# A change to a kernel

A Trainium2 kernel in raw Bass. Each change is traced through the code before it is run; then its result is given, and at the end why.

## The inputs

From the reference program:

~~~python
kernel_name = 'mk_seq_postln_d1_jaxref_r8_1ad984'
_drawn_inputs = setup_inputs
def setup_inputs(seed: int=0):
    np.random.seed(seed)
    _w = jnp.asarray
    def _L0_attn_setup():
        import jax, jax.numpy as jnp
        import numpy as np
        D_MODEL = 256
        N_HEADS = 32
        N_KV_HEADS = 8
        HEAD_DIM = D_MODEL // N_HEADS
        ROPE_BASE = 10000.0
        def _rope_cos_sin(seq_len, dtype):
            inv_freq = 1.0 / ROPE_BASE ** (jnp.arange(0, HEAD_DIM, 2, dtype=jnp.float32) / HEAD_DIM)
            t = jnp.arange(seq_len, dtype=jnp.float32)
            freqs = jnp.einsum('i,j->ij', t, inv_freq)
            emb = jnp.concatenate([freqs, freqs], axis=-1)
            return (jnp.cos(emb).astype(dtype), jnp.sin(emb).astype(dtype))
        def _rotate_half(x):
            x1, x2 = (x[..., :HEAD_DIM // 2], x[..., HEAD_DIM // 2:])
            return jnp.concatenate([-x2, x1], axis=-1)
        key = jax.random.key(seed)
        ks = jax.random.split(key, 5)
        B, S = (1, 256)
        x = jax.random.normal(ks[0], (B, S, D_MODEL), dtype=jnp.float32)
        sc = 1.0 / np.sqrt(D_MODEL)
        Wq = jax.random.normal(ks[1], (D_MODEL, D_MODEL), dtype=jnp.float32) * sc
        Wk = jax.random.normal(ks[2], (N_KV_HEADS * HEAD_DIM, D_MODEL), dtype=jnp.float32) * sc
        Wv = jax.random.normal(ks[3], (N_KV_HEADS * HEAD_DIM, D_MODEL), dtype=jnp.float32) * sc
        Wo = jax.random.normal(ks[4], (D_MODEL, D_MODEL), dtype=jnp.float32) * sc
        return {'x': x, 'Wq': Wq, 'Wk': Wk, 'Wv': Wv, 'Wo': Wo}
    _L0_attn_in = _L0_attn_setup()
    def _L0_ffn_setup():
        import jax, jax.numpy as jnp
        import numpy as np
        def _sparsify_2to4(h):
            B, S, I = h.shape
            g = h.reshape(B, S, I // 4, 4)
            a = jnp.abs(g)
            _, idx = jax.lax.top_k(a, 2)
            pos = jnp.arange(4)
            mask = (pos == idx[..., 0:1]) | (pos == idx[..., 1:2])
            return (g * mask.astype(g.dtype)).reshape(B, S, I)
        key = jax.random.key(seed)
        k1, k2, k3, k4 = jax.random.split(key, 4)
        B, S, H, I = (4, 256, 256, 1024)
        x = jax.random.normal(k1, (B, S, H), dtype=jnp.float32)
        w_gate = jax.random.normal(k2, (H, I), dtype=jnp.float32) / np.sqrt(H)
        w_up = jax.random.normal(k3, (H, I), dtype=jnp.float32) / np.sqrt(H)
        w_down = jax.random.normal(k4, (I, H), dtype=jnp.float32) / np.sqrt(I)
        return {'x': x, 'w_gate': w_gate, 'w_up': w_up, 'w_down': w_down}
    _L0_ffn_in = _L0_ffn_setup()
    _d = {'L0_attn_x': _L0_attn_in['x'], 'L0_attn_Wq': _L0_attn_in['Wq'], 'L0_attn_Wk': _L0_attn_in['Wk'], 'L0_attn_Wv': _L0_attn_in['Wv'], 'L0_attn_Wo': _L0_attn_in['Wo'], 'L0_ffn_w_gate': _L0_ffn_in['w_gate'], 'L0_ffn_w_up': _L0_ffn_in['w_up'], 'L0_ffn_w_down': _L0_ffn_in['w_down']}
    _x0 = _d['L0_attn_x']
    _d['L0_attn_x'] = jax.random.normal(jax.random.fold_in(jax.random.key(seed), 1), (8, 512, 256), dtype=_x0.dtype)
    del _x0
    return _d
def setup_inputs(seed=0):
    import zlib
    import numpy as np
    out = dict(_drawn_inputs(seed))
    spreads = {}
    factors = {}
    for name, (base, spread) in spreads.items():
        noise = np.random.default_rng([zlib.crc32(name.encode()), seed]).standard_normal(out[name].shape)
        drawn = base * np.exp(spread * noise) if base else spread * noise
        out[name] = jnp.asarray(drawn.astype(out[name].dtype))
    for name, factor in factors.items():
        out[name] = (out[name] * factor).astype(out[name].dtype)
    return out
~~~

## The kernel

This version passes the check below. Parts that the changes do not touch are left out, as marked.

~~~python
from contextlib import ExitStack
import numpy as np
import concourse.bass as bass
from concourse import mybir
F32 = mybir.dt.float32
BF16 = mybir.dt.bfloat16
F32R = mybir.dt.float32r
ALU = mybir.AluOpType
ACT = mybir.ActivationFunctionType
AX = mybir.AxisListType
P = 128
B, S, D = 8, 512, 256
H, KV, HD = 32, 8, 8
I = 1024
TT = S // P
KC = D // P
QK = (H + KV) * HD
QKV = QK + KV * HD
GROUPS = H // 4
SLOTS = H
PARTS = 3
AUG = 96
SCALE = HD ** -0.5
EPS = 1e-5
LEAD = 12
HALF = S // 2
WINDOW = (19, 3)
WO_AT, GU_AT, DN_AT, DN_END = 0, 6, 17, 22
MAG_AT, COMPARE_AT, SPARSE_AT = (10, 14), (11, 15), (13, 17)
MB_USES = [
    ((0, 0), "qkv0", "A"), ((0, 2), "qkv1", "A"), ((1, 0), "qkv2", "A"), ((1, 2), "ott7", "F"),
    ((2, 0), "qkv3", "A"), ((2, 2), "oT1", "F"), ((5, 2), "mt1", "B"), ((6, 0), "ott0", "B"),
    ((6, 2), "xT1", "F"), ((10, 0), "ott1", "B"), ((11, 1), "pT0", "A"), ((12, 1), "pT1", "A"),
    ((13, 0), "pT2", "A"), ((13, 2), "mt2", "B"), ((14, 0), "ott2", "B"), ((14, 2), "pT3", "A"),
    ((15, 2), "pT4", "A"), ((17, 2), "ott3", "B"), ((18, 2), "oT0", "B"), ((21, 2), "mt3", "B"),
    ((22, 0), "ott4", "B"), ((22, 2), "xT0", "B"), ((26, 0), "ott5", "B"), ((29, 2), "mt0", "M"),
    ((30, 0), "ott6", "B"),
]
PT_ORDER = [(0, 0), (1, 0), (2, 0), (0, 2), (1, 2), (2, 2), (0, 1), (1, 1), (2, 1)]
LAG = {"A": 1, "M": 1, "B": 0, "F": -1}
ROPE_CHUNKS = ((0, P), (P, P), (2 * P, 32), (2 * P + 32, 32))
def max_tile(n):
    q, r = n // 32, n % 32
    return 16 * (q % 2) + r // 2, 2 * (q // 2) + r % 2
def key_tile(slot, i):
    eight = slot // 4 % 4
    return 2 * eight + i // 2, i % 2, slot % 4, slot // 16
class Batch:
    def __init__(self, first, r=None, stride=2):
        self.first, self.r, self.stride = first, r, stride
    def plus(self, n):
        return Batch(self.first + n, self.r, self.stride)
    @property
    def real(self):
        return self.r is not None or 0 <= self.first < B
    @property
    def parity(self):
        return self.first % 2
    def count(self, per, more):
        v = self.first * per + more
        return max(v, 0) if self.r is None else v + self.r * (self.stride * per)
    @property
    def index(self):
        return self.count(1, 0)
def mb_count(step, name):
    n = 0
    for stage in "AMBF":
        per = sum(1 for _, _, s in MB_USES if s == stage)
        b = step.plus(LAG[stage])
        n = n + (b.count(per, 0) if step.r is not None else per * min(max(b.first, 0), B))
    here = 0
    for _, use, stage in MB_USES:
        if step.plus(LAG[stage]).real:
            here += 1
        if use == name:
            return n + here
    raise KeyError(name)
class Unit:
    def __init__(self, batch, half):
        self.batch, self.half = batch, half
    @property
    def real(self):
        return self.batch.real
    @property
    def last(self):
        return self.batch.r is None and (self.batch.first, self.half) == (B - 1, 1)
    def count(self, per, more):
        return self.batch.count(2 * per, per * self.half + more)
def units(step, slot):
    last, this = step.plus(-1), step
    for unit, at in ((Unit(last, 0), slot + SLOTS - WINDOW[0]), (Unit(last, 1), slot - WINDOW[1]),
                     (Unit(this, 0), slot - WINDOW[0])):
        if unit.real:
            yield unit, at
def ma_bank(unit, name):
    if name == "dn":
        return 1 if unit.last else 0
    return 1 if name == "wo" else (int(name[2:]) + 1) % 2
def ma_count(unit, name):
    at = {"wo": 0, "dn": 11}[name] if name in ("wo", "dn") else 2 + int(name[2:])
    v = unit.count(10, at)
    return v if unit.batch.r is not None else min(max(v, 1), 20 * B)
def ma_free(unit, name):
    v = ma_count(unit, name) - 2
    return v if unit.batch.r is not None else max(v, 0)
def steps(eng):
    for it in range(-1, 2):
        yield Batch(it)
    with eng.Fori(0, 2) as r:
        yield Batch(2, r)
        yield Batch(3, r)
    for it in range(6, B + 1):
        yield Batch(it)
def layer_kernel(nc, x, xT, wqkv, wo, wg, wu, wd, ident, cos, sin, out):
    nc.disable_value_cache = True
    with ExitStack() as ctx:
        def sb(name, shape, dt=F32):
            return ctx.enter_context(nc.sbuf_tensor(name, shape, dt))
        def ps(name, shape, dt=F32):
            return ctx.enter_context(nc.psum_tensor(name, shape, dt))
        def sem(name):
            return ctx.enter_context(nc.semaphore(name))
        wqkv_sb = sb("wqkv_sb", [P, KC, QKV])
        wo_sb = sb("wo_sb", [P, KC, D])
        wgu_sb = sb("wgu_sb", [P, 2, 2, KC, 8, P], F32R)
        wd_sb = sb("wd_sb", [P, 8, D])
        id_f = sb("id_f", [P, P])
        id_b = sb("id_b", [P, P], BF16)
        cos_sb = sb("cos_sb", [P, TT, HD])
        sin_sb = sb("sin_sb", [P, TT, HD])
        half_neg = sb("half_neg", [P, 2])
        v_raw = sb("v_raw", [P, TT, KV * HD])
        rot_s = [sb(f"rot_s{n}", [P, TT, w]) for n, w in enumerate((P, 32))]
        part = sb("part", [P, PARTS, TT, QK], BF16)
        part_T = sb("part_T", [P, len(PT_ORDER), S], BF16)
        xT_sb = part[:].rearrange("p i t f -> p (i t f)")[:, 0:2 * KC * S].bitcast(F32).rearrange("p (k s) -> p k s", k=KC)
        q_stack = [sb(f"q_stack{n}", [P, H, S], BF16) for n in range(2)]
        k_stack = [sb(f"k_stack{n}", [P, KV, S], BF16) for n in range(2)]
        v_aug = [sb(f"v_aug{n}", [P, TT, KV, 32]) for n in range(2)]
        row_max = sb("row_max", [P, 2, 2, H // 2])
        max_rest = sb("max_rest", [P, 2, H // 2])
        neg_part = sb("neg_part", [P, 2, PARTS, H // 2], BF16)
        neg_T = sb("neg_T", [PARTS * H // 2, 2, HALF], BF16)
        prob = sb("prob", [P, 8, S])
        oT_sb = sb("oT_sb", [P, S])
        recip = sb("recip", [P, 2, 8])
        o_sb = sb("o_sb", [P, 2, D])
        feat_high = sb("feat_high", [P, KC, HALF], F32R)
        feat_rest = sb("feat_rest", [P, KC, HALF], F32R)
        xr = sb("xr", [P, TT, D])
        stats = sb("stats", [P, TT, 6])
        mv = sb("mv", [P, TT, 2])
        var_eps = sb("var_eps", [P, TT])
        rstd = sb("rstd", [P, TT])
        gate = sb("gate", [P, 2, 256])
        hid = sb("hid", [P, 8, HALF])
        mag = sb("mag", [P, 4, 256])
        attn_T = mag[:, 0:KC, :]
        beats = sb("beats", [P, 6, 256], BF16)
        wins = sb("wins", [P, 4, 256], BF16)
        def gu_in(r):
            return prob[:, 4 * r:4 * r + 4, :].rearrange("p n t -> p (n t)").rearrange("p (k f m) -> p k f m", k=KC, f=8)
        ps_m = ps("ps_m", [P, 2, 512])
        ps_s = ps("ps_s", [P, 2, 512])
        ps_o = ps("ps_o", [P, 512])
        ma = ps("ma", [P, 2, 512])
        mb = ps("mb", [P, 512])
        mb_b = mb[:, :].bitcast(BF16)
        def qk_of(b):
            if b.r is None and b.first == 0:
                return hid[:].rearrange("p n t -> p (n t)")[:, 0:TT * QK].rearrange("p (t f) -> p t f", t=TT)
            flat = part_T[:].rearrange("p c s -> p (c s)")[:, 0:2 * TT * QK].bitcast(F32)
            return flat.rearrange("p (t f) -> p t f", t=TT)
        def qkv_bank(b, tt):
            return (mb, ps_o, ps_s[:, 0, :], ps_s[:, 1, :])[tt] if b.r is None and b.first == 0 else mb
        early_in = sem("early_in")
        weights_in = sem("weights_in")
        consts_set = sem("consts_set")
        stack_set = [sem("stack_set0"), sem("stack_set1")]
        zeroed = sem("zeroed")
        weights_split = sem("weights_split")
        weights_high = sem("weights_high")
        high_made = sem("high_made")
        xT_in = sem("xT_in")
        x_in = sem("x_in")
        ma_filled, ma_read = sem("ma_filled"), sem("ma_read")
        mb_filled, mb_read = sem("mb_filled"), sem("mb_read")
        v_built = sem("v_built")
        parts_made = sem("parts_made")
        first_q = sem("first_q")
        first_q_step = sem("first_q_step")
        first_k_step = sem("first_k_step")
        stack_in = [sem("stack_in0"), sem("stack_in1")]
        scored = sem("scored")
        maxed = sem("maxed")
        neg_made = sem("neg_made")
        aug_in = [sem("aug_in0"), sem("aug_in1")]
        st_ready = sem("st_ready")
        exp_done = sem("exp_done")
        pv_done = sem("pv_done")
# ... lines 201 to 209 left out
        mag_made = sem("mag_made")
        compared = sem("compared")
        wins_made = sem("wins_made")
        sparse_made = sem("sparse_made")
# ... lines 214 to 234 left out
        def split(eng, ops, qk, cols, done, n, made):
            q = qk[:, :, cols]
            for i in range(PARTS):
                eng.wait_ge(done, n + 2 * i)
                eng.sem_inc(passed, 1)
                cast = ops.tensor_copy(part[:, i, :, cols], q)
                if i == PARTS - 1:
                    cast.then_inc(made, 1)
                    break
                cast.then_inc(done, 1)
                eng.wait_ge(done, n + 2 * i + 1)
                ops.tensor_tensor(q, q, part[:, i, :, cols], ALU.subtract).then_inc(done, 1)
        def normalise(eng, ops, unit, norm, k):
            tt = 2 * unit.half + k
            eng.wait_ge(rstd_made[norm], unit.count(1, 1))
            eng.sem_inc(passed, 1)
            ops.tensor_scalar(xr[:, tt, :], xr[:, tt, :], mv[:, tt, 0:1], rstd[:, tt:tt + 1],
                              ALU.subtract, ALU.mult).then_inc(ln_done[norm], 1)
        def count_wins(eng, ops, unit, t):
            eng.wait_ge(compared, unit.count(2, t + 1))
            eng.wait_ge(sparse_made, unit.count(2, t))
            m01, m23, m02, m13, m03, m12 = (beats[:, k, :] for k in range(6))
            ops.tensor_tensor(wins[:, 0, :], m02, m03, ALU.add)
            ops.tensor_tensor(wins[:, 1, :], m13, m12, ALU.add)
            ops.tensor_tensor(wins[:, 2, :], m02, m12, ALU.add)
            ops.tensor_tensor(wins[:, 3, :], m03, m13, ALU.add).then_inc(wins_step, 1)
            eng.wait_ge(wins_step, unit.count(2, t + 1))
            ops.tensor_tensor(wins[:, 0, :], wins[:, 0, :], m01, ALU.add)
            ops.tensor_tensor(wins[:, 1, :], wins[:, 1, :], m01, ALU.subtract)
            ops.tensor_tensor(wins[:, 2, :], m23, wins[:, 2, :], ALU.subtract)
            ops.tensor_tensor(wins[:, 3, :], wins[:, 3, :], m23, ALU.add).then_inc(wins_made, 1)
        @block.sync
        def _(sp):
# ... lines 268 to 273 left out
            def send_q(b, half, i):
                for j in range(PARTS):
                    row = 24 * i + 8 * j
                    sp.dma_start(q_stack[b.parity][row:row + 8, 16 * half:16 * half + 16, :],
                                 part_T[:, PT_ORDER.index((i, half)), :]).then_inc(stack_in[half], 16)
            def send_k(b, half, j):
                for i in range(PARTS):
                    row = 24 * i + 8 * j
                    sp.dma_start(k_stack[b.parity][row:row + 8, 4 * half:4 * half + 4, :],
                                 part_T[32 * half:32 * half + 32, PT_ORDER.index((j, 2)), :]).then_inc(stack_in[half], 16)
            def move_x(unit, store):
                sl = slice(2 * unit.half, 2 * unit.half + 2)
                dram = (out if store else x)[unit.batch.index].rearrange("(t p) d -> p t d", p=P)[:, sl, :]
                if store:
                    sp.wait_ge(ln_done[1], unit.count(2, 2))
                    sp.dma_start(dram, xr[:, sl, :]).then_inc(out_done, 16)
                else:
                    sp.wait_ge(out_done, unit.count(16, -16))
                    sp.dma_start(xr[:, sl, :], dram).then_inc(x_in, 16)
            def move_maxima(step, b, q):
                sp.wait_ge(mb_read, mb_count(step, f"mt{q}"))
                hf, hh = q // 2, q % 2
                sp.dma_start(q_stack[b.parity][AUG:AUG + 3, 16 * hh:16 * hh + 16, HALF * hf:HALF * hf + HALF],
                             neg_T[:, q % 2, :]).then_inc(aug_in[q % 2], 16)
            for step in steps(sp):
# ... lines 299 to 305 left out
                if bA.real:
                    if bA.first < 2 and bA.r is None:
                        sp.wait_ge(stack_set[bA.first], 1 + bA.first)
                    sp.wait_ge(pv_done, bA.plus(-2).count(32, 32))
                    sp.wait_ge(mb_read, mb_count(step, "pT0"))
                    send_q(bA, 0, 0)
                    send_q(bA, 0, 1)
                    sp.wait_ge(mb_read, mb_count(step, "pT1"))
                    send_q(bA, 0, 2)
                    send_k(bA, 0, 0)
                    sp.wait_ge(mb_read, mb_count(step, "pT2"))
                    send_k(bA, 0, 1)
                    send_k(bA, 0, 2)
# ... lines 319 to 325 left out
                if bA.real:
                    sp.wait_ge(mb_read, mb_count(step, "pT3"))
                    send_q(bA, 1, 0)
                    send_q(bA, 1, 1)
                    sp.wait_ge(mb_read, mb_count(step, "pT4"))
                    send_q(bA, 1, 2)
                if bA.plus(1).real:
# ... lines 333 to 342 left out
        def _(pe):
            pe.wait_ge(early_in, 16 * 4)
            def max_scores(b, n):
                head, qt = max_tile(n)
                if n == 0:
                    pe.wait_ge(stack_in[0], b.count(288, 288))
                if n == 32:
                    pe.wait_ge(stack_in[1], b.count(288, 288))
                pe.wait_ge(maxed, b.count(128, n - 1))
                nc.tensor.matmul(ps_m[:, n % 2, :], q_stack[b.parity][0:AUG, head, qt * P:(qt + 1) * P],
                                 k_stack[b.parity][0:AUG, head // 4, :], start=True, stop=True).then_inc(scored, 1)
            def key_scores(step, slot, i):
                b = step.plus(LAG["B"])
                g, pair, kt, hf = key_tile(slot, i)
                n = 4 * slot + i
                head = 4 * g + 2 * pair
                if slot % 8 == 0 and i == 0:
                    pe.wait_ge(aug_in[slot // 8 % 2], b.count(32, 16 * (slot // 16 + 1)))
                pe.wait_ge(exp_done, b.count(128, n - 1))
                nc.tensor.matmul(ps_s[:, n % 2, :], k_stack[b.parity][0:AUG + 3, g, kt * P:(kt + 1) * P],
                                 q_stack[b.parity][0:AUG + 3, head:head + 2, HALF * hf:HALF * hf + HALF],
                                 start=True, stop=True).then_inc(st_ready, 1)
            def values(step, quad):
                b = step.plus(LAG["B"])
                if quad == 0:
                    pe.wait_ge(v_built, b.count(1, 1))
                if quad % 4 == 0:
                    pe.wait_ge(oT_copied, b.count(8, quad // 4))
                pe.wait_ge(exp_done, b.count(128, 4 * quad + 4))
                for i in range(4):
                    g, pair, kt, hf = key_tile(quad, i)
                    mm = nc.tensor.matmul(ps_o[32 * i:32 * i + 32, :], v_aug[b.parity][:, kt, g, :],
                                          prob[:, (4 * quad + i) % 8, :], start=(kt == 0), stop=(kt == 3))
                mm.then_inc(pv_done, 1)
            def side_mb(step, name, b):
                if name.startswith("qkv") and b.r is None and b.first == 0:
                    pass
                else:
                    pe.wait_ge(mb_read, mb_count(step, name) - 1)
                if name.startswith("ott"):
                    g = int(name[3:])
                    pe.wait_ge(oT_copied, b.count(8, g + 1))
                    for t in range(2):
                        for h in range(2):
                            mm = nc.tensor.transpose(mb[:, (2 * t + h) * P:(2 * t + h + 1) * P],
                                                     oT_sb[:, (2 * h + t) * P:(2 * h + t + 1) * P], id_f[:])
                elif name.startswith("oT"):
                    half = int(name[2:])
                    pe.wait_ge(mb_read, mb_count(step, "ott7" if half else "ott3"))
                    for kc in range(KC):
                        for t in range(2):
                            mm = nc.tensor.transpose(mb[:, (2 * kc + t) * P:(2 * kc + t + 1) * P],
                                                     o_sb[:, t, kc * P:(kc + 1) * P], id_f[:])
                elif name.startswith("xT"):
                    half = int(name[2:])
                    pe.wait_ge(ln_done[0], Unit(b, half).count(2, 2))
                    for kc in range(KC):
                        for t in range(2):
                            mm = nc.tensor.transpose(mb[:, (2 * kc + t) * P:(2 * kc + t + 1) * P],
                                                     xr[:, 2 * half + t, kc * P:(kc + 1) * P], id_f[:])
                elif name.startswith("qkv"):
                    tt = int(name[3:])
                    pe.wait_ge(xT_in, b.count(16, 16))
                    for kc in range(KC):
                        mm = nc.tensor.matmul(qkv_bank(b, tt)[:, 0:QKV], xT_sb[:, kc, tt * P:(tt + 1) * P], wqkv_sb[:, kc, :],
                                              start=(kc == 0), stop=(kc == KC - 1))
                elif name.startswith("pT"):
                    u = int(name[2:])
# ... lines 411 to 429 left out
            def project(step, unit, i):
                t, kc = i // 2, i % 2
                if i == 0:
                    pe.wait_ge(weights_in, 16 * 4)
                    pe.wait_ge(ma_read, ma_free(unit, "wo"))
                    pe.wait_ge(mb_read, mb_count(step, f"oT{unit.half}"))
                mm = nc.tensor.matmul(ma[:, ma_bank(unit, "wo"), t * D:(t + 1) * D], attn_T[:, kc, t * P:(t + 1) * P],
                                      wo_sb[:, kc, :], start=(kc == 0), stop=(kc == KC - 1))
                if i == 3:
                    mm.then_inc(ma_filled, 1)
            def gate_up(step, unit, f, i):
                kc = i % 2
                if i == 0:
                    pe.wait_ge(ma_read, ma_free(unit, f"gu{f}"))
                if f == 0 and i == 0:
                    pe.wait_ge(mb_read, mb_count(step, f"xT{unit.half}"))
                    pe.wait_ge(weights_split, 2)
                w, r = wgu_sb, i // 2
                out_ = ma[:, ma_bank(unit, f"gu{f}"), r * HALF:(r + 1) * HALF]
                high, rest = feat_high[:, kc, :], feat_rest[:, kc, :]
                nc.tensor.matmul(out_, w[:, 0, r, kc, f, :], rest, start=(kc == 0), stop=False)
                nc.tensor.matmul(out_, w[:, 1, r, kc, f, :], high, start=False, stop=False)
                mm = nc.tensor.matmul(out_, w[:, 0, r, kc, f, :], high, start=False, stop=(kc == KC - 1))
                if i == 3:
                    mm.then_inc(ma_filled, 1)
            def down(unit, k):
                t, n = k // 8, k % 8
                if k == 0:
                    pe.wait_ge(ma_read, ma_free(unit, "dn"))
                if k in (0, 4):
                    pe.wait_ge(sparse_made, unit.count(2, k // 4 + 1))
                mm = nc.tensor.matmul(ma[:, ma_bank(unit, "dn"), t * D:(t + 1) * D], hid[:, n, t * P:(t + 1) * P],
                                      wd_sb[:, n, :], start=(n == 0), stop=(n == 7))
                if k == 15:
                    mm.then_inc(ma_filled, 1)
            for step in steps(pe):
                bM, bB = step.plus(LAG["M"]), step.plus(LAG["B"])
                for slot in range(SLOTS):
                    for i in range(4):
# ... lines 469 to 474 left out
                        for unit, at in units(step, slot):
                            if at == WO_AT:
                                project(step, unit, i)
                            if GU_AT <= at < GU_AT + 8:
                                gate_up(step, unit, at - GU_AT, i)
                            if DN_AT <= at < DN_END and (i < 3 or at == DN_END - 1):
                                down(unit, 3 * (at - DN_AT) + i)
                        for at, name, stage in MB_USES:
                            b = step.plus(LAG[stage])
# ... lines 484 to 490 left out
        def _(act):
            act.wait_ge(early_in, 16 * 4)
            def exps(step, slot, i):
                b = step.plus(LAG["B"])
                n = 4 * slot + i
                if i == 0:
                    act.wait_ge(pv_done, b.count(32, slot - 1))
                if n == 0 and b.r is None and b.first == 0:
                    act.wait_ge(weights_split, 2)
                act.wait_ge(st_ready, b.count(128, n + 1))
                nc.scalar.activation(prob[:, n % 8, :], ps_s[:, n % 2, :], ACT.Exp, scale=SCALE).then_inc(exp_done, 1)
            def output_copy(b, g, last_use):
                act.wait_ge(pv_done, b.count(32, 4 * g + 4))
                if last_use is not None:
                    act.wait_ge(mb_filled, last_use)
                nc.scalar.copy(oT_sb[:], ps_o[:]).then_inc(oT_copied, 1)
            def side(step, slot, i):
                for at, name, stage in MB_USES:
                    b = step.plus(LAG[stage])
                    if at != (slot, i) or not b.real or name.startswith("ott"):
                        continue
                    act.wait_ge(mb_filled, mb_count(step, name))
                    if name.startswith("qkv"):
                        tt = int(name[3:])
                        if tt == 0:
                            act.wait_ge(parts_made, b.count(1, 0))
                            act.wait_ge(stack_in[0], b.count(288, 0))
                            act.wait_ge(stack_in[1], b.count(288, 0))
                            act.wait_ge(v_built, b.count(1, 0))
                        nc.scalar.copy(v_raw[:, tt, :], qkv_bank(b, tt)[:, QK:QKV])
                        nc.scalar.copy(qk_of(b)[:, tt, :], qkv_bank(b, tt)[:, 0:QK]).then_inc(mb_read, 1)
                    elif name.startswith("pT"):
                        u = int(name[2:])
                        chunks = PT_ORDER[2 * u:2 * u + 2]
                        if len({c < 2 for _, c in chunks}) == 1:
                            w = P if chunks[0][1] < 2 else KV * HD
                            cp = nc.scalar.copy(part_T[0:w, 2 * u:2 * u + len(chunks), :],
                                                mb_b[0:w, 0:len(chunks) * S].rearrange("p (k t) -> p k t", t=S))
                            cp.then_inc(mb_read, 1)
                        else:
                            nc.scalar.copy(part_T[0:P, 2 * u, :], mb_b[0:P, 0:S])
                            nc.scalar.copy(part_T[0:KV * HD, 2 * u + 1, :], mb_b[0:KV * HD, S:2 * S]).then_inc(mb_read, 1)
                    elif name.startswith("mt"):
                        q = int(name[2:])
                        act.wait_ge(aug_in[q % 2], b.count(32, 16 * (q // 2)))
                        n = PARTS * H // 2
                        nc.scalar.copy(neg_T[:, q % 2, :], mb_b[0:n, 0:HALF]).then_inc(mb_read, 1)
                    else:
                        unit = Unit(b, int(name[2:]))
                        if name.startswith("xT"):
                            act.wait_ge(ma_filled, ma_free(unit, "gu0"))
                            nc.scalar.copy(feat_high[:].rearrange("p k t -> p (k t)"), mb[:, :]).then_inc(high_made, 1)
                        else:
                            act.wait_ge(compared, unit.count(2, 0))
                            nc.scalar.copy(attn_T.rearrange("p k t -> p (k t)"), mb[:, :]).then_inc(mb_read, 1)
            for step in steps(act):
                bB, bF = step.plus(LAG["B"]), step.plus(LAG["F"])
                for slot in range(SLOTS):
                    if slot == 1 and bF.real:
                        output_copy(bF, 7, mb_count(step.plus(-1), "ott6"))
                    if slot % 4 == 1 and slot >= 5 and bB.real:
                        g = slot // 4 - 1
                        prev = f"ott{g - 1}" if g else "ott7"
                        output_copy(bB, g, mb_count(step, prev) if g or bF.real else None)
                    for i in range(4):
                        if bB.real:
                            exps(step, slot, i)
                        for unit, at in units(step, slot):
                            if i == 0 and GU_AT < at <= GU_AT + 8:
                                f = at - GU_AT - 1
                                act.wait_ge(ma_filled, ma_count(unit, f"gu{f}"))
                                nc.scalar.activation(gate[:, f % 2, :], ma[:, ma_bank(unit, f"gu{f}"), 0:HALF], ACT.Tanh,
                                                     scale=0.5).then_inc(tanh_done, 1)
                            if i == 3 and at in MAG_AT:
                                t = MAG_AT.index(at)
                                act.wait_ge(ma_read, ma_count(unit, f"gu{4 * t + 3}"))
                                act.wait_ge(compared, unit.count(2, t))
                                nc.scalar.activation(mag[:], hid[:, 4 * t:4 * t + 4, :], ACT.Abs).then_inc(mag_made, 1)
                        side(step, slot, i)
                    if step.r is None and step.first == -1 and slot == 16:
                        nc.scalar.mul(q_stack[1][:].bitcast(F32).rearrange("p h t -> p (h t)"),
                                      id_f[:, 0:1].broadcast_to([P, H * S // 2]), 0.0).then_inc(stack_set[1], 1)
        @block.vector
        def _(dve):
            nc.vector.memset(k_stack[0][:].bitcast(F32), 0.0).then_inc(zeroed, 1)
            nc.vector.memset(q_stack[0][:].bitcast(F32), 0.0)
            dve.wait_ge(zeroed, 1)
            nc.vector.memset(k_stack[0][AUG:AUG + 3, :, :], 1.0).then_inc(stack_set[0], 1)
            dve.wait_ge(early_in, 16 * 4)
            nc.vector.tensor_copy(id_b[:], id_f[:]).then_inc(consts_set, 1)
            def row_maximum(b, n):
                head, qt = max_tile(n)
                q = n // 32
                if n % 32 == 0:
                    dve.wait_ge(neg_made, b.count(4, q - 1))
                dve.wait_ge(scored, b.count(128, n + 1))
                nc.vector.tensor_reduce(row_max[:, q % 2, qt % 2, head % 16:head % 16 + 1], ps_m[:, n % 2, :],
                                        AX.X, ALU.max).then_inc(maxed, 1)
            def normalise_group(step, b, name):
                g = int(name[3:])
                dve.wait_ge(mb_filled, mb_count(step, name))
                t = mb[:, :].rearrange("p (t i c) -> p t i c", t=2, i=8)
                nc.vector.reciprocal(recip[:], t[:, :, :, HD]).then_inc(recip_made, 1)
                dve.wait_ge(recip_made, b.count(8, g + 1))
                o = o_sb[:, :, 64 * (g % 4):64 * (g % 4) + 64].rearrange("p t (i d) -> p t i d", i=8)
                nc.vector.tensor_tensor(o, t[:, :, :, 0:HD], recip[:].unsqueeze(3).broadcast_to([P, 2, 8, HD]),
                                        ALU.mult).then_inc(mb_read, 1)
            def residual(unit, norm, name):
                dve.wait_ge(ma_filled, ma_count(unit, name))
                sl = xr[:, 2 * unit.half:2 * unit.half + 2, :]
                nc.vector.tensor_tensor(sl, ma[:, ma_bank(unit, name), :].rearrange("p (k d) -> p k d", k=2), sl,
                                        ALU.add).then_inc(ma_read, 1)
            def statistics(unit, norm, name, k):
                tt = 2 * unit.half + k
                dve.wait_ge(ma_read, ma_count(unit, name))
                nc.vector.bn_stats(stats[:, tt, :], xr[:, tt, :]).then_inc(summed[norm], 1)
                dve.wait_ge(summed[norm], unit.count(2, k + 1))
                dve.sem_inc(passed, 1)
                nc.vector.bn_aggr(mv[:, tt, :], stats[:, tt, :]).then_inc(stat_made[norm], 1)
            def swiglu(unit, f):
                dve.wait_ge(tanh_done, unit.count(8, f + 1))
                g, bank = gate[:, f % 2, :], ma_bank(unit, f"gu{f}")
                nc.vector.scalar_tensor_tensor(out=g, in0=g, scalar=1.0, in1=ma[:, bank, 0:HALF],
                                               op0=ALU.add, op1=ALU.mult).then_inc(gate_made, 1)
                dve.wait_ge(gate_made, unit.count(8, f + 1))
                nc.vector.scalar_tensor_tensor(out=hid[:, f, :], in0=g, scalar=0.5, in1=ma[:, bank, HALF:2 * HALF],
                                               op0=ALU.mult, op1=ALU.mult).then_inc(ma_read, 1)
            def compare(unit, t, piece):
                if piece == 0:
                    dve.wait_ge(mag_made, unit.count(2, t + 1))
                    dve.wait_ge(wins_made, unit.count(2, t))
                    nc.vector.tensor_tensor(beats[:, 0:2, :], mag[:, 0:4:2, :], mag[:, 1:4:2, :], ALU.is_ge)
                elif piece == 1:
                    nc.vector.tensor_tensor(beats[:, 2:4, :], mag[:, 0:2, :], mag[:, 2:4, :], ALU.is_ge)
                else:
                    nc.vector.tensor_tensor(beats[:, 4, :], mag[:, 0, :], mag[:, 3, :], ALU.is_ge)
                    nc.vector.tensor_tensor(beats[:, 5, :], mag[:, 1, :], mag[:, 2, :], ALU.is_ge).then_inc(compared, 1)
            def sparsify(unit, t, j):
                if j == 0:
                    dve.wait_ge(wins_made, unit.count(2, t + 1))
                op, bound = ((ALU.is_ge, 2.0), (ALU.is_ge, 1.0), (ALU.is_ge, 0.0), (ALU.is_le, 1.0))[j]
                h = hid[:, 4 * t + j, :]
                last = nc.vector.scalar_tensor_tensor(out=h, in0=wins[:, j, :], scalar=bound, in1=h,
                                                      op0=op, op1=ALU.mult)
                if j == 3:
                    last.then_inc(sparse_made, 1)
            for step in steps(dve):
                bM, bB, bF = (step.plus(LAG[s]) for s in "MBF")
                if step.r is None and step.first == -1:
                    dve.wait_ge(mb_read, mb_count(step, "qkv3"))
                    for half in range(2):
                        rotate(dve, nc.vector, qk_of(step.plus(1)), half, first_q_step, 7 * half)
                        split(dve, nc.vector, qk_of(step.plus(1)), slice(P * half, P * half + P), first_q_step, 7 * half + 3, first_q)
                    nc.vector.memset(k_stack[1][:].bitcast(F32), 0.0).then_inc(zeroed, 1)
                    dve.wait_ge(zeroed, 2)
                    nc.vector.memset(k_stack[1][AUG:AUG + 3, :, :], 1.0).then_inc(stack_set[1], 1)
                for slot in range(SLOTS):
                    for i in range(4):
                        if slot < H - LEAD and bB.real:
                            row_maximum(bB, 4 * (slot + LEAD) + i)
                        if slot >= H - LEAD and bM.real:
                            row_maximum(bM, 4 * (slot + LEAD - H) + i)
                        for at, name, stage in MB_USES:
                            b = step.plus(LAG[stage])
                            if at == (slot, i) and b.real and name.startswith("ott"):
                                if name == "ott0" and bF.real:
                                    dve.wait_ge(mb_filled, mb_count(step, "oT1"))
                                if name == "ott4":
                                    dve.wait_ge(mb_filled, mb_count(step, "oT0"))
                                normalise_group(step, b, name)
                        for unit, at in units(step, slot):
                            if i == 0 and at == WO_AT + 4:
                                dve.wait_ge(high_made, unit.count(1, 1))
                                nc.vector.tensor_tensor(feat_rest[:].rearrange("p k t -> p (k t)"), mb[:, :],
                                                        feat_high[:].rearrange("p k t -> p (k t)").bitcast(F32), ALU.subtract).then_inc(mb_read, 1)
                            if i == 1 and at == WO_AT + 1:
                                dve.wait_ge(x_in, unit.count(16, 16))
                                residual(unit, 0, "wo")
                            if i >= 2 and at == WO_AT + 1:
                                statistics(unit, 0, "wo", i - 2)
                            if i in (1, 2) and at == WO_AT + 2:
                                normalise(dve, nc.vector, unit, 0, i - 1)
                            if i == 1 and GU_AT < at <= GU_AT + 8:
                                swiglu(unit, at - GU_AT - 1)
                            if i >= 1 and at in COMPARE_AT:
                                compare(unit, COMPARE_AT.index(at), i - 1)
                                if i == 3 and unit.last:
                                    count_wins(dve, nc.vector, unit, COMPARE_AT.index(at))
                            if at in SPARSE_AT:
                                sparsify(unit, SPARSE_AT.index(at), i)
                            if i == 1 and at == DN_END:
                                residual(unit, 1, "dn")
                            if i >= 2 and at == DN_END:
                                statistics(unit, 1, "dn", i - 2)
                            if i in (1, 2) and at == DN_END + 1 and unit.last:
                                normalise(dve, nc.vector, unit, 1, i - 1)
        @block.gpsimd
        def _(pool):
            for n in range(2):
                nc.gpsimd.memset(v_aug[n][:], 0.0).then_inc(v_zeroed, 1)
            nc.gpsimd.memset(half_neg[:], -0.5)
            pool.wait_ge(v_zeroed, 2)
            nc.gpsimd.memset(v_aug[0][:, :, :, HD:HD + 1], 1.0)
            nc.gpsimd.memset(v_aug[1][:, :, :, HD:HD + 1], 1.0).then_inc(consts_set, 1)
            pool.wait_ge(early_in, 16 * 4)
            def build_v(step, b):
                pool.wait_ge(mb_read, mb_count(step, "qkv3"))
                pool.wait_ge(pv_done, b.plus(-2).count(32, 32))
                pool.sem_inc(passed, 1)
                nc.gpsimd.tensor_copy(v_aug[b.parity][:, :, :, 0:HD],
                                      v_raw[:].rearrange("p t (k d) -> p t k d", d=HD)).then_inc(v_built, 1)
            def split_negated(b, q, last_transposed):
                m = row_max[:, q % 2]
                if last_transposed is not None:
                    pool.wait_ge(mb_filled, last_transposed)
                pool.wait_ge(maxed, b.count(128, 32 * (q + 1)))
                pool.sem_inc(passed, 1)
                k = 4 * q
                nc.gpsimd.tensor_scalar(neg_part[:, :, 0, :], m, -1.0, None, ALU.mult).then_inc(neg_step, 1)
                pool.wait_ge(neg_step, b.count(16, k + 1))
                nc.gpsimd.tensor_tensor(max_rest[:], m, neg_part[:, :, 0, :], ALU.add).then_inc(neg_step, 1)
                pool.wait_ge(neg_step, b.count(16, k + 2))
                pool.sem_inc(passed, 1)
                nc.gpsimd.tensor_scalar(neg_part[:, :, 1, :], max_rest[:], -1.0, None, ALU.mult).then_inc(neg_step, 1)
                pool.wait_ge(neg_step, b.count(16, k + 3))
                nc.gpsimd.tensor_tensor(max_rest[:], max_rest[:], neg_part[:, :, 1, :], ALU.add).then_inc(neg_step, 1)
                pool.wait_ge(neg_step, b.count(16, k + 4))
                pool.sem_inc(passed, 1)
                nc.gpsimd.tensor_scalar(neg_part[:, :, 2, :], max_rest[:], -1.0, None, ALU.mult).then_inc(neg_made, 1)
            def inverse_std(unit, norm):
                pool.wait_ge(stat_made[norm], unit.count(2, 2))
                pool.sem_inc(passed, 1)
                sl = slice(2 * unit.half, 2 * unit.half + 2)
                nc.gpsimd.tensor_scalar(var_eps[:, sl], mv[:, sl, 1], EPS, None, ALU.add).then_inc(var_made[norm], 1)
                pool.wait_ge(var_made[norm], unit.count(1, 1))
                nc.gpsimd.tensor_tensor(rstd[:, sl], var_eps[:, sl], half_neg[:], ALU.pow).then_inc(rstd_made[norm], 1)
            for step in steps(pool):
                bA, bM, bB = (step.plus(LAG[s]) for s in "AMB")
                for slot in range(SLOTS):
                    if slot == 4 and bB.real:
                        split_negated(bB, 1, mb_count(step.plus(-1), "mt0"))
                    if slot in (12, 20) and bB.real:
                        split_negated(bB, slot // 8 + 1, mb_count(step, f"mt{slot // 8}"))
                    if slot == 28 and bM.real:
                        split_negated(bM, 0, mb_count(step, "mt3") if bB.real else None)
                    for unit, at in units(step, slot):
                        if at == WO_AT + 1:
                            inverse_std(unit, 0)
                        if at in COMPARE_AT and not unit.last:
                            count_wins(pool, nc.gpsimd, unit, COMPARE_AT.index(at))
                        if at == DN_END:
                            inverse_std(unit, 1)
                            if not unit.last:
                                for k in range(2):
                                    normalise(pool, nc.gpsimd, unit, 1, k)
                    if bA.real and slot == 3:
                        pool.wait_ge(mb_read, mb_count(step, "qkv3"))
                    if bA.real and bA.r is None and bA.first == 0:
                        if slot == 3:
                            rotate(pool, nc.gpsimd, qk_of(bA), 2, first_k_step, 0)
                            rotate(pool, nc.gpsimd, qk_of(bA), 3, first_k_step, 3)
                            split(pool, nc.gpsimd, qk_of(bA), slice(2 * P, QK), first_k_step, 6, parts_made)
                            build_v(step, bA)
                            pool.wait_ge(weights_in, 16 * 4)
                            for r in range(2):
                                nc.gpsimd.tensor_copy(wgu_sb[:, 0, r], gu_in(r)).then_inc(weights_high, 1)
                            for r in range(2):
                                pool.wait_ge(weights_high, r + 1)
                                nc.gpsimd.tensor_tensor(wgu_sb[:, 1, r], gu_in(r), wgu_sb[:, 0, r].bitcast(F32),
                                                        ALU.subtract).then_inc(weights_split, 1)
                    elif bA.real:
                        n = bA.plus(-1).count(16, 0)
                        if 3 <= slot < 3 + len(ROPE_CHUNKS):
                            rotate(pool, nc.gpsimd, qk_of(bA), slot - 3, rot_step, n + 3 * (slot - 3))
                        if slot == 7:
                            pool.wait_ge(mb_filled, mb_count(step.plus(-1), "pT4"))
                            split(pool, nc.gpsimd, qk_of(bA), slice(0, QK), rot_step, n + 12, parts_made)
                            build_v(step, bA)
def kernel(L0_attn_x, L0_attn_Wq, L0_attn_Wk, L0_attn_Wv, L0_attn_Wo, L0_ffn_w_gate, L0_ffn_w_up, L0_ffn_w_down):
    import concourse.bacc as _bacc
    from concourse.bass_utils import run_bass_kernel_spmd as _run
    x = np.asarray(L0_attn_x)
    wq = np.asarray(L0_attn_Wq).reshape(2, H // 2, HD, D).transpose(0, 2, 1, 3).reshape(H * HD, D)
    wk = np.asarray(L0_attn_Wk).reshape(2, KV // 2, HD, D).transpose(0, 2, 1, 3).reshape(KV * HD, D)
    wqkv = np.concatenate([wq, wk, np.asarray(L0_attn_Wv)], axis=0)
    def chunks(w):
        return w.reshape(KC, P, -1).transpose(1, 0, 2)
    def hidden_tiles(w):
        return w.reshape(KC, P, 2, P, 4).transpose(1, 0, 2, 4, 3).reshape(P, KC, 8, P)
    inv = (1.0 / np.float32(10000.0) ** (np.arange(0, HD, 2, dtype=np.float32) / HD)).astype(np.float32)
    ang = np.arange(S, dtype=np.float32)[:, None] * inv[None, :]
    cos = np.concatenate([np.cos(ang), np.cos(ang)], axis=1).reshape(TT, P, HD).transpose(1, 0, 2)
    sin = np.concatenate([-np.sin(ang), np.sin(ang)], axis=1).reshape(TT, P, HD).transpose(1, 0, 2)
    data = {
        "x": x,
        "xT": x.reshape(B, S, KC, P).transpose(0, 3, 2, 1),
        "wqkv": chunks(wqkv.T),
        "wo": chunks(np.asarray(L0_attn_Wo).T.reshape(4, 4, 2, HD, D).transpose(0, 2, 1, 3, 4).reshape(D, D)),
# ... lines 789 to 796 left out
    for name, a in data.items():
        a = np.ascontiguousarray(a)
        arrays[f"in_{name}"] = a
        args.append(nc.dram_tensor(f"in_{name}", a.shape, mybir.dt.from_np(a.dtype), kind="ExternalInput").ap())
    args.append(nc.dram_tensor("out_0", (B, S, D), F32, kind="ExternalOutput").ap())
# ... lines 802 to 804 left out
~~~

## The check

Each version is built for the chip and then run in the instruction-level simulator with its race detector on. The run must end, and the outputs must be finite and agree with the reference within bounds. A version can fail by a data race, a semaphore race, a deadlock, NaN or inf, wrong values, a read of memory that it has not written, or a refusal by the build. The simulator fills memory that was never written with NaN and refuses most reads of bytes that still belong to an earlier tile.

## Change 1, to the kernel above

~~~diff
--- before.py
+++ after.py
@@ -25,15 +25,15 @@
 LEAD = 12
 HALF = S // 2
 WINDOW = (19, 3)
-WO_AT, GU_AT, DN_AT, DN_END = 0, 6, 17, 22
+WO_AT, NORM_AT, REST_AT, GU_AT, DN_AT, DN_END = 0, 2, 5, 6, 17, 22
 MAG_AT, COMPARE_AT, SPARSE_AT = (10, 14), (11, 15), (13, 17)
 MB_USES = [
     ((0, 0), "qkv0", "A"), ((0, 2), "qkv1", "A"), ((1, 0), "qkv2", "A"), ((1, 2), "ott7", "F"),
     ((2, 0), "qkv3", "A"), ((2, 2), "oT1", "F"), ((5, 2), "mt1", "B"), ((6, 0), "ott0", "B"),
-    ((6, 2), "xT1", "F"), ((10, 0), "ott1", "B"), ((11, 1), "pT0", "A"), ((12, 1), "pT1", "A"),
+    ((7, 2), "xT1", "F"), ((10, 0), "ott1", "B"), ((11, 1), "pT0", "A"), ((12, 1), "pT1", "A"),
     ((13, 0), "pT2", "A"), ((13, 2), "mt2", "B"), ((14, 0), "ott2", "B"), ((14, 2), "pT3", "A"),
     ((15, 2), "pT4", "A"), ((17, 2), "ott3", "B"), ((18, 2), "oT0", "B"), ((21, 2), "mt3", "B"),
-    ((22, 0), "ott4", "B"), ((22, 2), "xT0", "B"), ((26, 0), "ott5", "B"), ((29, 2), "mt0", "M"),
+    ((22, 0), "ott4", "B"), ((23, 2), "xT0", "B"), ((26, 0), "ott5", "B"), ((29, 2), "mt0", "M"),
     ((30, 0), "ott6", "B"),
 ]
 PT_ORDER = [(0, 0), (1, 0), (2, 0), (0, 2), (1, 2), (2, 2), (0, 1), (1, 1), (2, 1)]
@@ -152,10 +152,10 @@
         mv = sb("mv", [P, TT, 2])
         var_eps = sb("var_eps", [P, TT])
         rstd = sb("rstd", [P, TT])
-        gate = sb("gate", [P, 2, 256])
+        gate = sb("gate", [P, 2, HALF])
+        attn_T = gate
         hid = sb("hid", [P, 8, HALF])
         mag = sb("mag", [P, 4, 256])
-        attn_T = mag[:, 0:KC, :]
         beats = sb("beats", [P, 6, 256], BF16)
         wins = sb("wins", [P, 4, 256], BF16)
         def gu_in(r):
@@ -541,8 +541,8 @@
                             act.wait_ge(ma_filled, ma_free(unit, "gu0"))
                             nc.scalar.copy(feat_high[:].rearrange("p k t -> p (k t)"), mb[:, :]).then_inc(high_made, 1)
                         else:
-                            act.wait_ge(compared, unit.count(2, 0))
-                            nc.scalar.copy(attn_T.rearrange("p k t -> p (k t)"), mb[:, :]).then_inc(mb_read, 1)
+                            act.wait_ge(ma_read, ma_free(unit, "gu0"))
+                            nc.scalar.copy(attn_T[:].rearrange("p k t -> p (k t)"), mb[:, :]).then_inc(mb_read, 1)
             for step in steps(act):
                 bB, bF = step.plus(LAG["B"]), step.plus(LAG["F"])
                 for slot in range(SLOTS):
@@ -659,16 +659,16 @@
                                     dve.wait_ge(mb_filled, mb_count(step, "oT0"))
                                 normalise_group(step, b, name)
                         for unit, at in units(step, slot):
-                            if i == 0 and at == WO_AT + 4:
+                            if i == 0 and at == REST_AT:
                                 dve.wait_ge(high_made, unit.count(1, 1))
                                 nc.vector.tensor_tensor(feat_rest[:].rearrange("p k t -> p (k t)"), mb[:, :],
                                                         feat_high[:].rearrange("p k t -> p (k t)").bitcast(F32), ALU.subtract).then_inc(mb_read, 1)
-                            if i == 1 and at == WO_AT + 1:
+                            if i == 1 and at == NORM_AT:
                                 dve.wait_ge(x_in, unit.count(16, 16))
                                 residual(unit, 0, "wo")
-                            if i >= 2 and at == WO_AT + 1:
+                            if i >= 2 and at == NORM_AT:
                                 statistics(unit, 0, "wo", i - 2)
-                            if i in (1, 2) and at == WO_AT + 2:
+                            if i in (1, 2) and at == NORM_AT + 1:
                                 normalise(dve, nc.vector, unit, 0, i - 1)
                             if i == 1 and GU_AT < at <= GU_AT + 8:
                                 swiglu(unit, at - GU_AT - 1)
@@ -734,7 +734,7 @@
                     if slot == 28 and bM.real:
                         split_negated(bM, 0, mb_count(step, "mt3") if bB.real else None)
                     for unit, at in units(step, slot):
-                        if at == WO_AT + 1:
+                        if at == NORM_AT:
                             inverse_std(unit, 0)
                         if at in COMPARE_AT and not unit.last:
                             count_wins(pool, nc.gpsimd, unit, COMPARE_AT.index(at))
~~~

### Trace

1. The hunks in order.
 - Constants: new `NORM_AT` = 2 and `REST_AT` = 5; xT1 moves from (6, 2) to (7, 2) and xT0 from (22, 2) to (23, 2) in `MB_USES` (bank `mb`, its counts).
 - Buffers: `gate` is written as [P, 2, HALF], with HALF = 256, so its size is unchanged. `attn_T` becomes `gate` instead of `mag[:, 0:KC, :]`.
 - ACT copy of oT: the wait on `compared` gives way to `act.wait_ge(ma_read, ma_free(unit, "gu0"))`.
 - DVE: feat_rest moves from at 4 to at 5, residual and statistics from 1 to 2, normalise from 2 to 3.
 - Pool: `inverse_std(unit, 0)` moves from at 1 to at 2.

2. Order of `mb` uses. Does the list still run in time order? Near the first move it reads mt1 (5,2), ott0 (6,0), xT1 (7,2), ott1 (10,0). Near the second it reads mt3 (21,2), ott4 (22,0), xT0 (23,2), ott5 (26,0). `mb_count` counts by list position, and that position still agrees with the slots. PE issues each use, except the first batch's qkv, at its slot behind `mb_read >= mb_count - 1`, so the counts stay consistent.

3. Timeline of a unit. `units` gives Unit(this, 0) at = slot − 19, Unit(last, 1) at = slot − 3, and Unit(last, 0) at = slot + 13. Unit u+1 therefore trails unit u by 16 slots.
 For unit 0 (batch 0, half 0) in step 0: oT0 at slot 18, project at 19, residual at 21, normalise at 22, xT0 at (23, 2), feat_rest at 24, gate_up from 25. On DVE, slot 22 runs ott4's normalise_group at i = 0 and normalise at i = 1 and 2. The xT0 transposes wait on `ln_done[0]`, which those normalises raise. feat_rest at slot 24 waits on `high_made` from ACT at slot 23. Nothing in this chain waits on something later.

4. The alias, unit 0. Who writes those bytes before `project` reads them? ACT copies oT0 into gate and increments `mb_read`, and `project` waits on `mb_count(step, "oT0")`. The next writer is tanh of gu0, behind `ma_filled >= 2`. That fill is a matmul issued after wo's matmuls on PE, and the Trainium skill's TensorE page says MATMULs start and complete in program order. So project's reads are over before gate is overwritten. The ACT copy reads PSUM fp32 and writes SBUF fp32, which is legal.

5. The new wait's value. `ma_count` for unit u (u = 2·batch + half) is count(10, at), with wo at 0, gu f at 2 + f, dn at 11, clamped to 1..160.
 - Unit 0: wo = max(0, 1) = 1, gu0..gu7 = 2..9, dn = 11.
 - Unit 1: wo = 10, gu0 = 12, up to gu7 = 19, dn = 21.
 wo of unit 1 therefore sits between gu7 of unit 0 (9) and dn of unit 0 (11).
 `ma_free(unit, "gu0")` is ma_count − 2. For unit 0 it is 0, which passes at once. For unit 1 it is 12 − 2 = 10, exactly the count of unit 1's own wo. This fits the name: gu0 and wo share bank 1, and gu0 must find wo read out.

6. Question: can `ma_read` reach 10 before unit 1's attention copy runs? Take step 1, slot 2, i = 2. The oT1 use has stage F, so b is batch 0 and the unit is Unit(0, 1), that is u = 1. ACT waits for `ma_read >= 10`.
 Increments of `ma_read` available by then: residual "wo" of unit 0 gives 1. The eight swiglu calls of unit 0 run at at = 7..14, the last at slot 1 of step 1, and bring it to 9. Two printed places increment it, `residual` and `swiglu`.
 The tenth could come only from the next residual on DVE. Candidates: residual "wo" of unit 1 at at = 2, which is slot 5 of step 1, and residual "dn" of unit 0 at at = 22, which is slot 9 of step 1.

7. Could dn of unit 0 supply the tenth? The DVE stream reaches slot 5 before slot 9, and the skill has VectorE's queue as strict FIFO. At slot 5 `residual(unit, 0, "wo")` runs `dve.wait_ge(ma_filled, ma_count(unit, name))` with 10, so the dn residual stands behind it. `ma_filled` is 9 after gu7 of unit 0. The next increment in PE order is project of unit 1 at slot 3 of step 1. The `down` of unit 0 ends at at = 21, slot 8, behind project on the same engine. So neither `ma_filled` nor `ma_read` can reach 10 by way of dn.

8. What does project of unit 1 need? `pe.wait_ge(mb_read, mb_count(step, f"oT{unit.half}"))` with half = 1. The increment that completes that count is the `.then_inc(mb_read, 1)` of the very ACT copy held in step 6. Could another `mb_read` increment meet it? The next use of `mb`, mt1 at (5, 2), is later on PE and is read by ACT behind the held wait. qkv3 at (2, 0) comes before oT1 in the list and is already counted.
 The cycle is closed: ACT's copy of oT1 waits on `ma_read` 10, which needs DVE's residual of wo(1), which needs `ma_filled` 10, which needs PE's project(1), which needs ACT's copy of oT1.

9. Does the old wait show the difference? It was `compared >= unit.count(2, 0)` = 2 for unit 1, both comparisons of unit 0, raised at at = 15, i.e. slot 2 of step 1, with no dependence on unit 1 itself. The xT copy uses the same `ma_free(unit, "gu0")` number, but against `ma_filled` and after project, so there it is reachable. The number is too high by one for this copy: all of unit 0's gu reads make 9.

10. Anything failing sooner? Up to step 1 slot 2, unit 0 alone uses the changed path. `mag` loses a writer, and its remaining ACT writer still waits on `compared` for the previous t. feat_high is still shared between ACT and DVE through `high_made`. Both readers of `mb` for xT0 are ordered by that same semaphore. No race is visible there. Parts of side_mb, rotate and kernel are left out, and the cycle does not rest on them.

11. Weighing. The riskiest change is the wait on the attention copy, and it does not close: unit 1's copy waits for the reading of a projection that consumes that copy. Every schedule meets it at step 1, slot 2. ACT, PE and DVE then stall, and the others follow. The forecast is a hang.

Verdict before the run: it deadlocks (chance of passing: 3 in 100).

### Result

The version deadlocked.

~~~text
DeadlockException: Deadlock detected!
simulate(): machine quiescent with 45 timeline(s) still parked — deadlock:
  core 0 I-12477: parked on SemWait { wait: SyncWait { sync_type: semaphore, id: 112, ant_name: Some("ma_read"), wait_mode: sem_ge_imm, wait_value: Some(10), wait_reg: None }, receive_overhead_ns: 8 }
  core 0 I-166: parked on SemWait { wait: SyncWait { sync_type: semaphore, id: 114, ant_name: Some("mb_read"), wait_mode: sem_ge_imm, wait_value: Some(39), wait_reg: None }, receive_overhead_ns: 0 }
  core 0 I-17844: parked on SemWait { wait: SyncWait { sync_type: semaphore, id: 122, ant_name: Some("scored"), wait_mode: sem_ge_imm, wait_value: Some(190), wait_reg: None }, receive_overhead_ns: 7 }
  core 0 I-22575: parked on SemWait { wait: SyncWait { sync_type: semaphore, id: 123, ant_name: Some("maxed"), wait_mode: sem_ge_imm, wait_value: Some(192), wait_reg: None }, receive_overhead_ns: 8 }
  core 0 I-2257: parked on SemWait { wait: SyncWait { sync_type: semaphore, id: 114, ant_name: Some("mb_read"), wait_mode: sem_ge_imm, wait_value: Some(38), wait_reg: None }, receive_overhead_ns: 29 }
[cut]
~~~

## Trying a fix

Steps 6 to 9 already hold the fault: `ma_read` 10 is ACT's oT1 copy in step 1, and `mb_read` 38 is the count which that copy would complete and `project` awaits. The repair must wait for gu7 of the previous unit, 9, which is `ma_count(unit, "wo") - 1`.

~~~diff
--- before.py
+++ after.py
@@ -542,5 +542,5 @@
                             nc.scalar.copy(feat_high[:].rearrange("p k t -> p (k t)"), mb[:, :]).then_inc(high_made, 1)
                         else:
-                            act.wait_ge(ma_read, ma_free(unit, "gu0"))
+                            act.wait_ge(ma_read, ma_count(unit, "wo") - 1)
                             nc.scalar.copy(attn_T[:].rearrange("p k t -> p (k t)"), mb[:, :]).then_inc(mb_read, 1)
             for step in steps(act):
~~~

The new wait is 0 for unit 0, 9 for unit 1 and 19 for unit 2: always the last `swiglu` of the previous unit, which DVE issues one slot before the copy and which is the last reader of `gate`. The next increment of `ma_read` comes only after this copy's own projection, so no semaphore race appears. Using `ma_free(unit, "wo")` would give 8 and leave gu7 racing. The left-out lines and the moved slots are the remaining risk. Chance of passing: 90 in 100.

The patched version passed the check.

The pass confirms that 9 is reachable for unit 1 and shows no race; the patched version was not run on a chip. The patch cures the cycle, keeps the alias and gives up no part of the change. No run tested 8, and "would give 8 and leave gu7 racing", like "must wait for gu7", is too strong: oT1's transposes wait for ott7's `mb_read` (and oT0's for ott3's), which DVE raises behind gu7's `swiglu`, and the copy waits for those transposes.

## Why change 1 failed

The rule comes from the code: a wait must not require an increment that needs the waiting instruction itself or anything queued behind it on its engine. Before the change the copy wrote `mag` and waited for a count of `compared` that the previous unit completes. A wait for the moved alias may ask only for a count that needs neither this copy nor anything queued behind it, and the one borrowed from `ma_free` includes this unit's own `residual`.

A chip would hang too (not run): the cycle lies in the program's own semaphores, and the Trainium skill's page on debugging hangs lists unsatisfiable waits as a cause.

The trace in hindsight. Steps 5 to 8 decided it, and they hold. Step 7's argument about slot 5 of DVE holds as order, though the parked `scored` 190 (128 + 62, so n = 61) places DVE at slot 3, i = 1, before that residual. This changes nothing in the cycle. Step 9's "too high by one" agrees with the patched version's 9. Step 10's doubt about the left-out lines did not bear on the cycle; that no race hides there is supported only by the simulator pass of the patched version.

To carry over. When a buffer gets a new alias and the guarding wait borrows a count from a helper made for another use, compute that count for the second unit and check that no increment it includes depends on the instruction that waits or on one queued behind it.
